# A change to a kernel

A Trainium2 kernel in raw Bass. Each change is traced through the code before it is run; then its result is given, and at the end why.

## The inputs

From the reference program:

~~~python
kernel_name = 'mk_conv_seq_d1_conv_nchw256_22ac59'
~~~

The reference program's inputs, by name, type and shape:

~~~text
x: float32 [8, 256, 56, 56]
L0_conv_xq_w: float32 [512, 128]
L0_conv_xq_b: float32 [512]
L0_conv_xk_w: float32 [512, 128]
L0_conv_xk_b: float32 [512]
L0_conv_xv_w: float32 [512, 128]
L0_conv_xv_b: float32 [512]
L0_conv_xp_w: float32 [128, 512]
L0_conv_xp_b: float32 [128]
L0_conv_rel_x: float32 [4, 3136]
L0_conv_yq_w: float32 [512, 128]
L0_conv_yq_b: float32 [512]
L0_conv_yk_w: float32 [512, 128]
L0_conv_yk_b: float32 [512]
L0_conv_yv_w: float32 [512, 128]
L0_conv_yv_b: float32 [512]
L0_conv_yp_w: float32 [128, 512]
L0_conv_yp_b: float32 [128]
L0_conv_rel_y: float32 [4, 3136]
L0_conv_cp_w: float32 [256, 256]
L0_conv_cp_b: float32 [256]
L0_conv_m1_w: float32 [512, 256]
L0_conv_m1_b: float32 [512]
L0_conv_m2_w: float32 [256, 512]
L0_conv_m2_b: float32 [256]
L0_conv_ls1: float32 [256, 1, 1]
L0_conv_ls2: float32 [256, 1, 1]
~~~

## The kernel

This version passes the check below. Parts that the changes do not touch are left out, as marked.

~~~python
from contextlib import ExitStack
import concourse.bass as bass
from concourse import mybir
F32 = mybir.dt.float32
F32R = mybir.dt.float32r
ALU = mybir.AluOpType
ACT = mybir.ActivationFunctionType
AX_X = mybir.AxisListType.X
P = 128
B, DIM, L = 8, 256, 56
HW = L * L
NH = 4
HALF = DIM // 2
HD = DIM // 2
SCALE = float(HD) ** -0.5
T = DIM // P
FT = 2 * DIM // P
SEQ = 4
BLK = 2 * SEQ * L
STEPS_IMG = L // (2 * SEQ)
STEPS = B * STEPS_IMG
LAST = STEPS - STEPS_IMG
LQ = L // NH
PAD = 64
QW = 2 * SEQ * L
NCOL = 30
C_QB, C_VB, C_PB, C_CPB, C_M1B, C_M2B, C_LS1, C_LS2 = 0, 8, 16, 18, 20, 24, 26, 28
def axial_block_kernel(nc, x, wq, wk, wv, wpT, cpT, m1T, m2T, columns, ls_rows, rel_tiled, out):
    ctx = ExitStack()
    with ctx:
        def sb(name, shape, dt=F32):
            return ctx.enter_context(nc.sbuf_tensor(name, shape, dt))
        def bank(name):
            return ctx.enter_context(nc.psum_tensor(name, [P, 512], F32))
        def sem(name):
            return ctx.enter_context(nc.semaphore(name))
        ident = sb("ident", [P, P])
        cols = sb("cols", [P, NCOL])
        ls_bc = sb("ls_bc", [P, 2, DIM])
        rel = sb("rel", [P, T, 2, 2, L])
        u_hi = sb("u_hi", [P, T, NH, P], F32R)
        u_lo = sb("u_lo", [P, T, NH, P], F32R)
        u_bias = sb("u_bias", [P, T, NH])
        o_w = sb("o_w", [P, T, NH, NH, P])
        o_bias = sb("o_bias", [P, T, NH])
        cp_hi = sb("cp_hi", [P, T, DIM], F32R)
        cp_lo = sb("cp_lo", [P, T, DIM], F32R)
        m1_hi = sb("m1_hi", [P, T, 2 * DIM], F32R)
        m1_lo = sb("m1_lo", [P, T, 2 * DIM], F32R)
        m2_hi = sb("m2_hi", [P, FT, DIM], F32R)
        m2_lo = sb("m2_lo", [P, FT, DIM], F32R)
        cp_bias = sb("cp_bias", [P, T])
        m2_bias = sb("m2_bias", [P, T])
        y_image = sb("y_image", [P, 2 * HW])
# ... lines 55 to 57 left out
        x_pad = sb("x_pad", [P, T, 2 * SEQ, PAD])
# ... lines 59 to 61 left out
        score = sb("score", [P, QW])
# ... lines 63 to 66 left out
        prob = sb("prob", [P, 8, PAD])
# ... lines 68 to 70 left out
        ax = sb("ax", [P, HW])
        ay = sb("ay", [P, 2 * HW])
# ... lines 73 to 81 left out
        y_spare = y_image[:, 0:2 * T * BLK].rearrange("p (a t n) -> p a t n", a=2, t=T)
        nets = [net[:, :, :], y_spare[:, 0]]
        cpins = [hid[:, 0:T, :], y_spare[:, 1]]
        stage = ay[:, 0:2 * 4 * NH * P].rearrange("p (b w h c) -> p b w h c", b=2, w=4, h=NH) \
            if 2 * HW >= 2 * 4 * NH * P else None
        st_q, st_k, st_v, st_p = (stage[:, :, w] for w in range(4))
        st_cp = ax[:, 0:T * DIM].rearrange("p (t o) -> p t o", t=T)
        st_m1 = ax[:, T * DIM:3 * T * DIM].rearrange("p (t o) -> p t o", t=T)
        st_m2 = hid[:, :, 0:DIM]
        ps_score = bank("ps_score")
        ps_pt = bank("ps_pt")
        ps_z = [bank("ps_z0"), bank("ps_z1")]
        ps_un = [bank("ps_un0"), bank("ps_un1")]
        ps_mlp = [bank("ps_mlp0"), bank("ps_mlp1")]
        ps_o = [ps_un[1], ps_score, ps_pt, ps_z[0]]
        weights_in = sem("weights_in")
        rel_in = sem("rel_in")
        rel_zeroed = sem("rel_zeroed")
        pads_zeroed = sem("pads_zeroed")
        ident_made = sem("ident_made")
        prep_mm = sem("prep_mm")
        prep_act = sem("prep_act")
        prep_dve = sem("prep_dve")
        y_loaded = sem("y_loaded")
        x_loaded = sem("x_loaded")
        tail_loaded = sem("tail_loaded")
# ... lines 108 to 118 left out
        added = sem("added")
# ... lines 120 to 148 left out
        x_v = x
        out_v = out
        def chunk_of(ap, c, t0, nt):
            src = ap[bass.ds(c // STEPS_IMG, 1), t0 * P:(t0 + nt) * P, bass.ds((c % STEPS_IMG) * BLK, BLK)]
            return src.rearrange("b (t p) n -> p (b t) n", p=P)
        def y_block(buf, s):
            v = buf[:, :].rearrange("p (a h w) -> p a w h", a=2, h=L)
            img, q = s // STEPS_IMG, s % STEPS_IMG
            return v[:, bass.ds(img % 2, 1), bass.ds(q * 2 * SEQ, 2 * SEQ), :].rearrange("p a w h -> p (a w) h")
        block = ctx.enter_context(nc.Block())
        @block.sync
        def _(sp):
            for b in range(T):
                for w, src in enumerate((wq, wk, wv, wpT)):
                    sp.dma_start(stage[:, b, w], src[b].rearrange("(h d) c -> d h c", d=P)).then_inc(weights_in, 16)
            sp.dma_start(st_cp, cpT.rearrange("(t p) o -> p t o", p=P)).then_inc(weights_in, 16)
            sp.dma_start(st_m1, m1T.rearrange("(t p) o -> p t o", p=P)).then_inc(weights_in, 16)
            sp.dma_start(st_m2, m2T.rearrange("(t p) o -> p t o", p=P)).then_inc(weights_in, 16)
            for q in range(STEPS_IMG):
                sp.dma_start(y_image[:, q * BLK:(q + 1) * BLK], chunk_of(x_v, q, 1, 1)[:, 0, :]).then_inc(y_loaded, 16)
            sp.dma_start(x_raw[:, :], chunk_of(x_v, 0, 0, 1)[:, 0, :]).then_inc(x_loaded, 16)
            def load_y(s):
                sp.wait_ge(xpad_made, 2 * s + 2)
                sp.wait_ge(xlo_made, 2 * s + 2)
                n = s + STEPS_IMG
                at = (n // STEPS_IMG) % 2 * HW + n % STEPS_IMG * BLK
                sp.dma_start(y_image[:, bass.ds(at, BLK)], chunk_of(x_v, n, 1, 1)[:, 0, :]).then_inc(y_loaded, 16)
            def load_x(s):
                sp.wait_ge(xpad_made, 2 * s - 1)
                sp.wait_ge(xlo_made, 2 * s - 1)
                sp.dma_start(x_raw[:, :], chunk_of(x_v, s, 0, 1)[:, 0, :]).then_inc(x_loaded, 16)
# ... lines 180 to 184 left out
            def step(s, y=False, xr=False, tail=False, out=False):
                c = s - STEPS_IMG
                if y:
                    load_y(s)
                if out:
                    store(c - 1, 0)
                if xr:
                    load_x(s + 2)
                if tail:
                    sp.wait_ge(net_made, 2 * c + 2)
                    load_tail(c + 1)
            def last_image(c, buf, more=True):
                if more:
                    sp.wait_ge(net_made, 2 * c + 4)
                    load_tail(c + 2)
                store(c, buf)
# ... lines 201 to 217 left out
            last_image(STEPS - 1, 1, more=False)
            sp.wait_ge(stored, 16 * (STEPS + 1))
        @block.tensor
        def _(pe):
            mm = nc.tensor.matmul
            pe.wait_ge(weights_in, 16 * 11)
            pe.wait_ge(rel_in, 16 * (1 + 2 * T * NH + 2))
            for b in range(T):
                if b == 1:
                    pe.wait_ge(prep_act, 1)
                    pe.wait_ge(prep_dve, 7)
                for h in range(NH):
                    mm(ps_un[0][:, h * P:(h + 1) * P], st_q[:, b, h], st_k[:, b, h], start=True, stop=True)
                    mm(ps_o[h][:, :], st_v[:, b, h], st_p[:, b].rearrange("p m o -> p (m o)"), start=True, stop=True)
                for h in range(NH):
                    mm(ps_mlp[0][:, h:h + 1], st_k[:, b, h], cols[:, C_QB + b * NH + h:C_QB + b * NH + h + 1],
                       start=True, stop=True)
                for m in range(NH):
                    last = mm(ps_mlp[1][:, 0:NH], st_p[:, b, m], cols[:, C_VB + b * NH:C_VB + (b + 1) * NH],
                              start=(m == 0), stop=(m == NH - 1))
                last.then_inc(prep_mm, 1)
            pe.sem_inc(s_done, 2)
            pe.sem_inc(z_done, 1)
            pe.sem_inc(o_done, 3)
            pe.sem_inc(cp_done, 2)
            pe.sem_inc(m1_done, 4)
            pe.sem_inc(m2_done, 2)
            pe.wait_ge(ident_made, 2)
            pe.wait_ge(pads_zeroed, 3)
            pe.wait_ge(prep_act, 2)
            pe.wait_ge(prep_dve, 21)
            def three(ps, w_hi, w_lo, a_hi, a_lo, first, last):
                mm(ps, w_lo, a_hi, start=first, stop=False)
                mm(ps, w_hi, a_lo, start=False, stop=False)
                return mm(ps, w_hi, a_hi, start=False, stop=last)
            def values_t(g, k):
                br, kk = k // 2, k % 2
                pe.wait_ge(xpad_made, g // 2 + 1 if isinstance(g, int) else 2 * ((g - k) // 4) + br + 1)
                if not isinstance(g, int) or g:
                    pe.wait_ge(z0_out, g)
# ... lines 258 to 263 left out
            def scores(g, blk, k):
                br, kk = k // 2, k % 2
                pe.wait_ge(u_out, 4 * blk + 4)
                if not isinstance(g, int) or g:
                    pe.wait_ge(added, g)
                for pair in range(2):
                    for hp in range(2):
                        for sq in range(2):
                            n = 4 * kk + 2 * pair + sq
                            at = ((pair * 2 + hp) * 2 + sq) * L
                            last = mm(ps_score[:, at:at + L],
                                      u[:, br, n, 2 * hp:2 * hp + 2, :].rearrange("p h i -> p (h i)"),
                                      x_pad[:, br, n, 0:L], start=True, stop=True)
                last.then_inc(s_done, 1)
            def probs_t(g):
                pe.wait_ge(prob_made, g + 1)
                pe.wait_ge(pthi_made, g + 1)
                pe.wait_ge(ptlo_made, g + 1)
                for n in range(4):
                    last = nc.tensor.transpose(ps_pt[:, n * P:(n + 1) * P],
                                               prob[:, 2 * n:2 * n + 2, :].rearrange("p s j -> p (s j)"),
                                               ident[:, :])
                last.then_inc(pt_done, 1)
            def weigh(g, k, more):
                pe.wait_ge(pthi_made, g + 2)
                pe.wait_ge(ptlo_made, g + 2)
                pe.wait_ge(xthi_made, g + 1)
                pe.wait_ge(xtlo_made, g + 2 if more else g + 1)
                pe.wait_ge(z1_out, g + 1)
                pe.wait_ge(z0_out, g + 1)
# ... lines 294 to 387 left out
                    if tail and k >= 2:
                        expand(c, 2 * k - 4)
                        expand(c, 2 * k - 3)
            for m in range(6):
                queries(m // 4, m // 4, m % 4, m % 2, (u_out, m - 1) if m >= 2 else None)
            values_t(0, 0)
            scores(0, 0, 0)
            step(0, first=True)
            with pe.Fori(1, STEPS_IMG) as s:
                step(s)
            step(STEPS_IMG, tail=True)
            with pe.Fori(STEPS_IMG + 1, STEPS - 1) as s:
                step(s, tail=True, out=True)
            step(STEPS - 1, tail=True, out=True, last=True)
# ... lines 402 to 404 left out
            def last_image(c, more=True):
                for t in range(FT):
                    expand(c, t, first=isinstance(c, int) and c == LAST)
                if more:
                    compress(c + 1, first=False)
                contract(c, first=not more)
# ... lines 411 to 414 left out
            last_image(STEPS - 1, more=False)
        @block.scalar
        def _(act):
            act.dma_start(cols[:, :], columns).then_inc(rel_in, 16)
            for n in range(2):
                act.dma_start(ls_bc[:, n, :], ls_rows[n:n + 1, :].to_broadcast([P, DIM])).then_inc(rel_in, 16)
            act.wait_ge(rel_zeroed, 1)
            for b in range(T):
                for h in range(NH):
                    w = 2 * L - 1
                    src = rel_tiled[b, h, L - 1:L - 1 + L * (w - 1)].rearrange("(i j) -> i j", j=w - 1)[:, 0:L]
                    for sq in range(2):
                        act.dma_start(rel[PAD * (h % 2):PAD * (h % 2) + L, b, h // 2, sq, :], src).then_inc(rel_in, 16)
            for b in range(T):
                act.wait_ge(prep_mm, b + 1)
                nc.scalar.activation(u_hi[:, b].rearrange("p h c -> p (h c)"), ps_un[0][:, :], ACT.Copy,
                                     scale=SCALE).then_inc(prep_act, 1)
                if b == 0:
                    act.wait_ge(prep_dve, 1)
            act.sem_inc(pthi_made, 1)
            act.sem_inc(cpinhi_made, 2)
            act.sem_inc(z1_out, 1)
            def query_out(m, blk, h, br, bk):
                act.wait_ge(u_done, m + 1)
                if not isinstance(m, int) or blk:
                    act.wait_ge(s_done, 2 * blk)
                nc.scalar.activation(u[:, br, :, h, 0:L], ps_un[bk][:, 0:BLK].rearrange("p (s i) -> p s i", i=L),
                                     ACT.Identity, bias=u_bias[:, br, h:h + 1]).then_inc(u_out, 1)
# ... lines 443 to 489 left out
            def hidden(c, t):
# ... lines 491 to 494 left out
                act.wait_ge(m1_done, 4 * c + t + 5)
                nc.scalar.activation(hid[:, t, :], ps_mlp[t % 2][:, 0:BLK], ACT.Gelu,
                                     bias=cols[:, C_M1B + t:C_M1B + t + 1]).then_inc(hid_made, 1)
            act.wait_ge(prep_dve, 21)
            act.wait_ge(pads_zeroed, 3)
            for m in range(6):
                query_out(m, m // 4, m % 4, m // 4, m % 2)
            exps(0)
            with act.Fori(0, STEPS_IMG) as s:
                step(s)
            with act.Fori(STEPS_IMG, STEPS - 1) as s:
                step(s, tail=True)
            step(STEPS - 1, tail=True, last=True)
            def last_image(c, buf, more=True):
                hidden(c, 0)
                hidden(c, 1)
                if more:
                    split_cpin(c + 1, 0, 1)
                    split_cpin(c + 1, 1, 1)
                hidden(c, 2)
                hidden(c, 3)
                if more:
                    split_net(c + 1, 1 - buf)
# ... lines 518 to 523 left out
            last_image(STEPS - 1, 1, more=False)
        @block.vector
        def _(dve):
            nc.vector.memset(rel[:, :, :, :, :], 0.0).then_inc(rel_zeroed, 1)
            nc.vector.memset(x_pad[:, :, :, :], 0.0).then_inc(pads_zeroed, 1)
            nc.vector.memset(u[:, :, :, :, :], 0.0).then_inc(pads_zeroed, 1)
            nc.vector.memset(prob[:, :, :], 0.0).then_inc(pads_zeroed, 1)
            dve.wait_ge(weights_in, 16 * 11)
            dve.wait_ge(rel_in, 16 * (1 + 2 * T * NH + 2))
            dve.wait_ge(prep_mm, 1)
            for b in range(T):
                if b:
                    dve.wait_ge(prep_mm, 2)
                dve.wait_ge(prep_act, b + 1)
                nc.vector.scalar_tensor_tensor(out=u_lo[:, b].rearrange("p h c -> p (h c)"), in0=ps_un[0][:, :],
                                               scalar=SCALE, in1=u_hi[:, b].rearrange("p h c -> p (h c)").bitcast(F32),
                                               op0=ALU.mult, op1=ALU.subtract).then_inc(prep_dve, 1)
                for h in range(NH):
                    nc.vector.tensor_copy(o_w[:, b, h].rearrange("p m o -> p (m o)"), ps_o[h][:, :]).then_inc(prep_dve, 1)
                nc.vector.tensor_scalar(u_bias[:, b, :], ps_mlp[0][:, 0:NH], SCALE, None, ALU.mult).then_inc(prep_dve, 1)
                nc.vector.tensor_scalar(o_bias[:, b, :], ps_mlp[1][:, 0:NH], cols[:, C_PB + b:C_PB + b + 1], None,
                                        ALU.add).then_inc(prep_dve, 1)
            for i in range(T):
                nc.vector.tensor_tensor(st_cp[:, i, :], st_cp[:, i, :], ls_bc[:, 0, :], ALU.mult)
            nc.vector.tensor_tensor(cp_bias[:, :], cols[:, C_CPB:C_CPB + T], cols[:, C_LS1:C_LS1 + T], ALU.mult)
            nc.vector.tensor_tensor(m2_bias[:, :], cols[:, C_M2B:C_M2B + T], cols[:, C_LS2:C_LS2 + T], ALU.mult)
            for i in range(FT):
                last = nc.vector.tensor_tensor(st_m2[:, i, :], st_m2[:, i, :], ls_bc[:, 1, :], ALU.mult)
            last.then_inc(prep_dve, 1)
            nc.vector.tensor_copy(m1_hi[:, :, :].rearrange("p t o -> p (t o)"),
                                  st_m1.rearrange("p t o -> p (t o)")).then_inc(prep_dve, 1)
            dve.wait_ge(prep_dve, 15)
            nc.vector.tensor_copy(m2_hi[:, :, :], st_m2).then_inc(prep_dve, 1)
            nc.vector.tensor_copy(cp_hi[:, :, :], st_cp).then_inc(prep_dve, 1)
            dve.wait_ge(prep_dve, 16)
            nc.vector.tensor_tensor(m1_lo[:, :, :].rearrange("p t o -> p (t o)"), st_m1.rearrange("p t o -> p (t o)"),
                                    m1_hi[:, :, :].rearrange("p t o -> p (t o)").bitcast(F32),
                                    ALU.subtract).then_inc(prep_dve, 1)
            dve.wait_ge(prep_dve, 17)
            nc.vector.tensor_tensor(m2_lo[:, :, :], st_m2, m2_hi[:, :, :].bitcast(F32),
                                    ALU.subtract).then_inc(prep_dve, 1)
            dve.wait_ge(prep_dve, 18)
            nc.vector.tensor_tensor(cp_lo[:, :, :], st_cp, cp_hi[:, :, :].bitcast(F32),
                                    ALU.subtract).then_inc(prep_dve, 1)
            dve.wait_ge(prep_dve, 21)
            dve.wait_ge(pads_zeroed, 3)
            dve.sem_inc(z0_out, 1)
            dve.sem_inc(o_out, 3)
            dve.sem_inc(hidhi_made, 2)
# ... lines 573 to 576 left out
            def split_hi(blk, s, br):
                if br == 0:
                    dve.wait_ge(x_loaded, 16 * s + 16)
                    src = x_raw[:, :].rearrange("p (s i) -> p s i", i=L)
                else:
                    dve.wait_ge(y_loaded, 16 * STEPS_IMG * (s // STEPS_IMG + 1))
                    src = y_block(y_image, s)
                if not isinstance(blk, int) or blk >= 2:
                    dve.wait_ge(u_done, 4 * blk - 4)
                nc.vector.tensor_scalar(x_hi[:, br, :].rearrange("p (s i) -> p s i", i=L), src, 1.0, None,
                                        ALU.mult).then_inc(xhi_made, 1)
            def pad(blk, s, br):
                src = x_raw[:, :].rearrange("p (s i) -> p s i", i=L) if br == 0 else y_block(y_image, s)
                if not isinstance(blk, int) or blk >= 2:
                    dve.wait_ge(s_done, 2 * blk)
                    dve.wait_ge(xt_done, 2 * blk - 2)
                nc.vector.tensor_scalar(x_pad[:, br, :, 0:L], src, 1.0, None, ALU.mult).then_inc(xpad_made, 1)
            def softmax_a(g, k):
                br = k // 2
                dve.wait_ge(s_done, g + 3)
                if not isinstance(g, int) or g:
                    dve.wait_ge(exped, g)
                nc.vector.tensor_tensor(score[:, :].rearrange("p (a n) -> p a n", a=2),
                                        ps_score[:, 0:QW].rearrange("p (a n) -> p a n", a=2),
                                        rel[:, br].rearrange("p h s j -> p (h s j)").unsqueeze(1)
                                        .to_broadcast([P, 2, QW // 2]), ALU.add).then_inc(added, 1)
                rows = score[:, :].rearrange("p (n j) -> p n j", j=L)
                dve.wait_ge(added, g + 1)
                nc.vector.tensor_reduce(row_max[:, :], rows, AX_X, ALU.max).then_inc(maxed, 1)
                dve.wait_ge(maxed, g + 1)
                nc.vector.tensor_tensor(rows, rows, row_max[:, :].unsqueeze(2).to_broadcast([P, 8, L]),
                                        ALU.subtract).then_inc(shifted, 1)
            def softmax_b(g):
                dve.wait_ge(exped, g + 1)
                nc.vector.tensor_reduce(row_sum[:, :], expd[:, :].rearrange("p (n j) -> p n j", j=L), AX_X,
                                        ALU.add).then_inc(summed, 1)
                dve.wait_ge(summed, g + 1)
                if not isinstance(g, int) or g:
                    dve.wait_ge(prob_made, g)
                nc.vector.reciprocal(row_rec[:, :], row_sum[:, :]).then_inc(inverted, 1)
            def values_out(g, k):
                dve.wait_ge(xt_done, g + 1)
                if not isinstance(g, int) or g:
                    dve.wait_ge(z_done, g)
                nc.vector.tensor_copy(xt_hi[:, k % 2].rearrange("p a c -> p (a c)"),
                                      ps_z[0][:, 0:2 * P]).then_inc(xthi_made, 1)
                dve.wait_ge(xthi_made, g + 1)
                nc.vector.tensor_tensor(xt_lo[:, k % 2].rearrange("p a c -> p (a c)"), ps_z[0][:, 0:2 * P],
                                        xt_hi[:, k % 2].rearrange("p a c -> p (a c)").bitcast(F32),
                                        ALU.subtract).then_inc(xtlo_made, 1)
# ... lines 627 to 633 left out
            def attention_out(g, s, br, half, tail):
                dve.wait_ge(o_done, g + 2)
                src = ps_un[half][:, 0:BLK // 2].rearrange("p (n s i) -> p n s i", n=2, i=LQ)
                if br == 0:
                    if tail:
                        dve.wait_ge(cpin_x_made, s - STEPS_IMG + 1)
                    dst = ax[:, bass.ds(s % STEPS_IMG * BLK, BLK)].rearrange("p (s n i) -> p n s i", n=NH, i=LQ)
                else:
                    dst = y_block(ay, s).rearrange("p s (n i) -> p n s i", n=NH)
                heads = slice(2 * half, 2 * half + 2)
                bias = o_bias[:, br, heads].unsqueeze(2).unsqueeze(3).to_broadcast([P, 2, 2 * SEQ, LQ])
                nc.vector.tensor_tensor(dst[:, heads], src, bias, ALU.add).then_inc(o_out, 1)
            def normalise(g):
                dve.wait_ge(inverted, g + 1)
                if not isinstance(g, int) or g:
                    dve.wait_ge(pt_done, g)
                nc.vector.tensor_tensor(prob[:, :, 0:L], expd[:, :].rearrange("p (n j) -> p n j", j=L),
                                        row_rec[:, :].unsqueeze(2).to_broadcast([P, 8, L]),
                                        ALU.mult).then_inc(prob_made, 1)
            def step(s, tail=False, out=False, first=False, last=False):
                c = s - STEPS_IMG
                for k in range(4):
# ... lines 656 to 661 left out
                        split_hidden_hi(c - 1, 2)
                    if tail and k == 3:
                        split_hidden_hi(c, 0)
                    if more:
                        softmax_a(g + 1, (k + 1) % 4)
                    if k < 2 and not first:
                        attention_out(g, s - 1, 1, k, tail)
                    if k >= 2:
                        attention_out(g, s, 0, k - 2, tail)
                    if tail and k == 1:
                        add_input_y(c)
                    if more:
                        softmax_b(g + 1)
                        normalise(g + 1)
                    if not last:
                        if k % 2 == 0:
# ... lines 678 to 680 left out
                    if out and k == 0:
                        add_out(c - 1, 0)
                    if tail and k == 1:
                        split_cpin_y(c)
                        add_net(c, 0, 16 * c + 16)
                    if tail and k == 3:
                        split_hidden_lo(c)
# ... lines 688 to 694 left out
            def split_cpin_y(c, buf=0):
                dve.wait_ge(cp_done, 2 * c + 2)
                dve.wait_ge(cpinhi_made, 2 * c + 4)
                nc.vector.tensor_tensor(cpin_lo[:, 1, :], cpins[buf][:, 1, :], cpin_hi[:, 1, :].bitcast(F32),
                                        ALU.subtract).then_inc(cpinlo_y_made, 1)
# ... lines 700 to 707 left out
            def split_hidden_hi(c, t):
                dve.wait_ge(m2_done, 2 * c + 2)
                dve.wait_ge(hid_made, 4 * c + t + 2)
                nc.vector.tensor_copy(hid_hi[:, t:t + 2, :].rearrange("p t n -> p (t n)"),
                                      hid[:, t:t + 2, :].rearrange("p t n -> p (t n)")).then_inc(hidhi_made, 1)
# ... lines 713 to 718 left out
            def add_out(c, buf):
                for t in range(T):
                    dve.wait_ge(m2_done, 2 * c + t + 3)
                    nc.vector.scalar_tensor_tensor(out=nets[buf][:, t, :], in0=ps_mlp[t][:, 0:BLK],
                                                   scalar=m2_bias[:, t:t + 1], in1=nets[buf][:, t, :],
                                                   op0=ALU.add, op1=ALU.add).then_inc(out_made, 1)
            for b in range(T):
                split_hi(b, 0, b)
                pad(b, 0, b)
            values_out(0, 0)
            softmax_a(0, 0)
            softmax_b(0)
            normalise(0)
            step(0, first=True)
            with dve.Fori(1, STEPS_IMG) as s:
                step(s)
            step(STEPS_IMG, tail=True)
# ... lines 736 to 738 left out
            def last_image(c, buf, more=True):
                if more:
                    add_input_y(c + 1, 1)
                split_hidden_hi(c, 0)
                if more:
                    split_cpin_y(c + 1, 1)
                split_hidden_lo(c)
                split_hidden_hi(c, 2)
                if more:
                    add_net(c + 1, 1 - buf, 16 * c + 16)
                add_out(c, buf)
# ... lines 750 to 761 left out
        def _(pool):
            nc.gpsimd.memset(ident[:, :], 0.0).then_inc(ident_made, 1)
            pool.wait_ge(ident_made, 1)
            nc.gpsimd.affine_select(out=ident[:, :], in_=ident[:, :], compare_op=ALU.not_equal, fill=1.0, base=0,
                                    pattern=[[-1, P]], channel_multiplier=1).then_inc(ident_made, 1)
            pool.wait_ge(pads_zeroed, 3)
            def split_lo(blk, s, br):
                pool.wait_ge(xhi_made, blk + 1)
                pool.wait_ge(ident_made, 2)
                src = x_raw[:, :].rearrange("p (s i) -> p s i", i=L) if br == 0 else y_block(y_image, s)
                nc.gpsimd.tensor_tensor(x_lo[:, br, :].rearrange("p (s i) -> p s i", i=L), src,
                                        x_hi[:, br, :].rearrange("p (s i) -> p s i", i=L).bitcast(F32),
                                        ALU.subtract).then_inc(xlo_made, 1)
# ... lines 775 to 813 left out
            pool.sem_inc(hidlo_b_made, 1)
            for b in range(T):
                split_lo(b, 0, b)
            with pool.Fori(0, STEPS_IMG) as s:
                step(s)
            step(STEPS_IMG, tail=True)
            with pool.Fori(STEPS_IMG + 1, STEPS - 1) as s:
                step(s, tail=True, out=True)
            step(STEPS - 1, tail=True, out=True, last=True)
            def last_image(c, buf, more=True):
                if more:
                    add_input_x(c + 1, 1)
                    split_cpin_x(c + 1, 1)
                split_hidden(c)
                if more:
                    split_net(c + 1, 1 - buf)
# ... lines 830 to 837 left out
def kernel(**inputs):
# ... lines 839 to 848 left out
    arrays = {
# ... lines 850 to 859 left out
        "rel_tiled": np.tile(rel_rows, (1, 1, L)),
# ... lines 861 to 863 left out
    args = [nc.dram_tensor(k, v.shape, mybir.dt.from_np(v.dtype), kind="ExternalInput").ap() for k, v in arrays.items()]
    o = nc.dram_tensor("out", (B, DIM, HW), F32, kind="ExternalOutput").ap()
# ... lines 866 to 869 left out
~~~

## The check

Each version is built for the chip and then run in the instruction-level simulator with its race detector on. The run must end, and the outputs must be finite and agree with the reference within bounds. A version can fail by a data race, a semaphore race, a deadlock, NaN or inf, wrong values, a read of memory that it has not written, or a refusal by the build. The simulator fills memory that was never written with NaN and refuses most reads of bytes that still belong to an earlier tile. The race detector takes semaphore waits and drains, with what follows from them, as order. Queue order serves between TensorE's matmuls and transposes, except in the row-tile case below; on another engine it does not order a compute instruction's write after an earlier compute instruction's read, whatever the distance. It also counts as data races, when nothing orders them, two engines on one PSUM bank and 32-partition quadrant, reads included; two matmuls from different row tiles of one tiling mode into one bank and quadrant; and two Pool instructions in which different Q7 cores both read or both write the same 16 partitions, the cores being counted from each operand's start partition. A wait on an engine's compute instruction covers its earlier compute instructions. Most reads of SBUF or PSUM bytes last written under another tensor's name are refused, padding included.

## Change 1, to the kernel above

~~~diff
--- before.py
+++ after.py
@@ -37,7 +37,7 @@
         ident = sb("ident", [P, P])
         cols = sb("cols", [P, NCOL])
         ls_bc = sb("ls_bc", [P, 2, DIM])
-        rel = sb("rel", [P, T, 2, 2, L])
+        rel = sb("rel", [P, T, 2, L])
         u_hi = sb("u_hi", [P, T, NH, P], F32R)
         u_lo = sb("u_lo", [P, T, NH, P], F32R)
         u_bias = sb("u_bias", [P, T, NH])
@@ -82,26 +82,37 @@
         y_spare = y_image[:, 0:2 * T * BLK].rearrange("p (a t n) -> p a t n", a=2, t=T)
         nets = [net[:, :, :], y_spare[:, 0]]
         cpins = [hid[:, 0:T, :], y_spare[:, 1]]
-        stage = ay[:, 0:2 * 4 * NH * P].rearrange("p (b w h c) -> p b w h c", b=2, w=4, h=NH) \
-            if 2 * HW >= 2 * 4 * NH * P else None
+        stage = ay[:, 0:T * 4 * NH * P].rearrange("p (b w h c) -> p b w h c", b=T, w=4, h=NH)
         st_q, st_k, st_v, st_p = (stage[:, :, w] for w in range(4))
-        st_cp = ax[:, 0:T * DIM].rearrange("p (t o) -> p t o", t=T)
-        st_m1 = ax[:, T * DIM:3 * T * DIM].rearrange("p (t o) -> p t o", t=T)
+        spare = ay[:, T * 4 * NH * P:T * 4 * NH * P + 3 * T * DIM]
+        st_cp = spare[:, 0:T * DIM].rearrange("p (t o) -> p t o", t=T)
+        st_m1 = spare[:, T * DIM:3 * T * DIM].rearrange("p (t o) -> p t o", t=T)
         st_m2 = hid[:, :, 0:DIM]
         ps_score = bank("ps_score")
         ps_pt = bank("ps_pt")
         ps_z = [bank("ps_z0"), bank("ps_z1")]
         ps_un = [bank("ps_un0"), bank("ps_un1")]
         ps_mlp = [bank("ps_mlp0"), bank("ps_mlp1")]
-        ps_o = [ps_un[1], ps_score, ps_pt, ps_z[0]]
-        weights_in = sem("weights_in")
+        ps_o = [ps_z[1], ps_mlp[1], ps_pt, ps_mlp[0]]
+        vectors_in = sem("vectors_in")
+        qk_in = sem("qk_in")
+        vp_in = sem("vp_in")
         rel_in = sem("rel_in")
+        mlp_in = sem("mlp_in")
         rel_zeroed = sem("rel_zeroed")
         pads_zeroed = sem("pads_zeroed")
         ident_made = sem("ident_made")
-        prep_mm = sem("prep_mm")
-        prep_act = sem("prep_act")
-        prep_dve = sem("prep_dve")
+        u_prep = sem("u_prep")
+        o_prep = sem("o_prep")
+        uhi_prep = sem("uhi_prep")
+        ulo_prep = sem("ulo_prep")
+        obias_prep = sem("obias_prep")
+        o_even_prep = sem("o_even_prep")
+        o_odd_prep = sem("o_odd_prep")
+        bias_prep = sem("bias_prep")
+        mlp_scaled = sem("mlp_scaled")
+        mlp_hi_prep = sem("mlp_hi_prep")
+        mlp_lo_prep = sem("mlp_lo_prep")
         y_loaded = sem("y_loaded")
         x_loaded = sem("x_loaded")
         tail_loaded = sem("tail_loaded")
@@ -158,15 +169,19 @@
         block = ctx.enter_context(nc.Block())
         @block.sync
         def _(sp):
-            for b in range(T):
-                for w, src in enumerate((wq, wk, wv, wpT)):
-                    sp.dma_start(stage[:, b, w], src[b].rearrange("(h d) c -> d h c", d=P)).then_inc(weights_in, 16)
-            sp.dma_start(st_cp, cpT.rearrange("(t p) o -> p t o", p=P)).then_inc(weights_in, 16)
-            sp.dma_start(st_m1, m1T.rearrange("(t p) o -> p t o", p=P)).then_inc(weights_in, 16)
-            sp.dma_start(st_m2, m2T.rearrange("(t p) o -> p t o", p=P)).then_inc(weights_in, 16)
-            for q in range(STEPS_IMG):
-                sp.dma_start(y_image[:, q * BLK:(q + 1) * BLK], chunk_of(x_v, q, 1, 1)[:, 0, :]).then_inc(y_loaded, 16)
+            def load_weights(b, ws, sem_in):
+                for w in ws:
+                    src = (wq, wk, wv, wpT)[w]
+                    sp.dma_start(stage[:, b, w], src[b].rearrange("(h d) c -> d h c", d=P)).then_inc(sem_in, 16)
+            load_weights(0, (0, 1), qk_in)
             sp.dma_start(x_raw[:, :], chunk_of(x_v, 0, 0, 1)[:, 0, :]).then_inc(x_loaded, 16)
+            load_weights(1, (0, 1), qk_in)
+            sp.dma_start(y_image[:, 0:HW], x_v[0, P:2 * P, :]).then_inc(y_loaded, 16)
+            load_weights(0, (2, 3), vp_in)
+            load_weights(1, (2, 3), vp_in)
+            sp.dma_start(st_cp, cpT.rearrange("(t p) o -> p t o", p=P)).then_inc(mlp_in, 16)
+            sp.dma_start(st_m2, m2T.rearrange("(t p) o -> p t o", p=P)).then_inc(mlp_in, 16)
+            sp.dma_start(st_m1, m1T.rearrange("(t p) o -> p t o", p=P)).then_inc(mlp_in, 16)
             def load_y(s):
                 sp.wait_ge(xpad_made, 2 * s + 2)
                 sp.wait_ge(xlo_made, 2 * s + 2)
@@ -220,32 +235,38 @@
         @block.tensor
         def _(pe):
             mm = nc.tensor.matmul
-            pe.wait_ge(weights_in, 16 * 11)
-            pe.wait_ge(rel_in, 16 * (1 + 2 * T * NH + 2))
+            pe.wait_ge(vectors_in, 16)
             for b in range(T):
-                if b == 1:
-                    pe.wait_ge(prep_act, 1)
-                    pe.wait_ge(prep_dve, 7)
+                pe.wait_ge(qk_in, 32 * (b + 1))
                 for h in range(NH):
-                    mm(ps_un[0][:, h * P:(h + 1) * P], st_q[:, b, h], st_k[:, b, h], start=True, stop=True)
-                    mm(ps_o[h][:, :], st_v[:, b, h], st_p[:, b].rearrange("p m o -> p (m o)"), start=True, stop=True)
+                    mm(ps_un[b][:, h * P:(h + 1) * P], st_q[:, b, h], st_k[:, b, h], start=True, stop=True)
                 for h in range(NH):
-                    mm(ps_mlp[0][:, h:h + 1], st_k[:, b, h], cols[:, C_QB + b * NH + h:C_QB + b * NH + h + 1],
-                       start=True, stop=True)
-                for m in range(NH):
-                    last = mm(ps_mlp[1][:, 0:NH], st_p[:, b, m], cols[:, C_VB + b * NH:C_VB + (b + 1) * NH],
-                              start=(m == 0), stop=(m == NH - 1))
-                last.then_inc(prep_mm, 1)
+                    n = b * NH + h
+                    last = mm(ps_mlp[0][:, n:n + 1], st_k[:, b, h], cols[:, C_QB + n:C_QB + n + 1],
+                              start=True, stop=True)
+                last.then_inc(u_prep, 1)
+            def output_weights():
+                pe.wait_ge(vp_in, 64)
+                for b in range(T):
+                    for m in range(NH):
+                        last = mm(ps_mlp[0][:, (T + b) * NH:(T + b + 1) * NH], st_p[:, b, m],
+                                  cols[:, C_VB + b * NH:C_VB + (b + 1) * NH], start=(m == 0), stop=(m == NH - 1))
+                last.then_inc(o_prep, 1)
+                for b in range(T):
+                    for h in range(NH):
+                        if h == NH - 1 and b == 0:
+                            pe.wait_ge(ulo_prep, 4)
+                            pe.wait_ge(obias_prep, T)
+                        if b:
+                            pe.wait_ge(o_odd_prep if h % 2 else o_even_prep, h // 2 + 1)
+                        mm(ps_o[h][:, :], st_v[:, b, h], st_p[:, b].rearrange("p m o -> p (m o)"),
+                           start=True, stop=True).then_inc(o_prep, 1)
             pe.sem_inc(s_done, 2)
             pe.sem_inc(z_done, 1)
             pe.sem_inc(o_done, 3)
             pe.sem_inc(cp_done, 2)
             pe.sem_inc(m1_done, 4)
             pe.sem_inc(m2_done, 2)
-            pe.wait_ge(ident_made, 2)
-            pe.wait_ge(pads_zeroed, 3)
-            pe.wait_ge(prep_act, 2)
-            pe.wait_ge(prep_dve, 21)
             def three(ps, w_hi, w_lo, a_hi, a_lo, first, last):
                 mm(ps, w_lo, a_hi, start=first, stop=False)
                 mm(ps, w_hi, a_lo, start=False, stop=False)
@@ -270,7 +291,7 @@
                     for hp in range(2):
                         for sq in range(2):
                             n = 4 * kk + 2 * pair + sq
-                            at = ((pair * 2 + hp) * 2 + sq) * L
+                            at = ((hp * 2 + pair) * 2 + sq) * L
                             last = mm(ps_score[:, at:at + L],
                                       u[:, br, n, 2 * hp:2 * hp + 2, :].rearrange("p h i -> p (h i)"),
                                       x_pad[:, br, n, 0:L], start=True, stop=True)
@@ -280,8 +301,10 @@
                 pe.wait_ge(pthi_made, g + 1)
                 pe.wait_ge(ptlo_made, g + 1)
                 for n in range(4):
+                    pair, hp = n // 2, n % 2
+                    rows = slice(4 * hp + 2 * pair, 4 * hp + 2 * pair + 2)
                     last = nc.tensor.transpose(ps_pt[:, n * P:(n + 1) * P],
-                                               prob[:, 2 * n:2 * n + 2, :].rearrange("p s j -> p (s j)"),
+                                               prob[:, rows, :].rearrange("p s j -> p (s j)"),
                                                ident[:, :])
                 last.then_inc(pt_done, 1)
             def weigh(g, k, more):
@@ -388,13 +411,26 @@
                     if tail and k >= 2:
                         expand(c, 2 * k - 4)
                         expand(c, 2 * k - 3)
-            for m in range(6):
+            def first_queries(m):
                 queries(m // 4, m // 4, m % 4, m % 2, (u_out, m - 1) if m >= 2 else None)
+            pe.wait_ge(uhi_prep, T)
+            pe.wait_ge(ulo_prep, 2 * T)
+            for m in range(NH):
+                first_queries(m)
+            pe.wait_ge(ident_made, 2)
+            pe.wait_ge(pads_zeroed, 3)
             values_t(0, 0)
             scores(0, 0, 0)
+            output_weights()
+            first_queries(NH)
+            first_queries(NH + 1)
+            pe.wait_ge(o_even_prep, 2 * T)
+            pe.wait_ge(o_odd_prep, 2 * T)
             step(0, first=True)
             with pe.Fori(1, STEPS_IMG) as s:
                 step(s)
+            pe.wait_ge(mlp_hi_prep, 3)
+            pe.wait_ge(mlp_lo_prep, 3)
             step(STEPS_IMG, tail=True)
             with pe.Fori(STEPS_IMG + 1, STEPS - 1) as s:
                 step(s, tail=True, out=True)
@@ -415,22 +451,19 @@
             last_image(STEPS - 1, more=False)
         @block.scalar
         def _(act):
-            act.dma_start(cols[:, :], columns).then_inc(rel_in, 16)
-            for n in range(2):
-                act.dma_start(ls_bc[:, n, :], ls_rows[n:n + 1, :].to_broadcast([P, DIM])).then_inc(rel_in, 16)
+            act.dma_start(cols[:, :], columns).then_inc(vectors_in, 16)
             act.wait_ge(rel_zeroed, 1)
             for b in range(T):
                 for h in range(NH):
                     w = 2 * L - 1
                     src = rel_tiled[b, h, L - 1:L - 1 + L * (w - 1)].rearrange("(i j) -> i j", j=w - 1)[:, 0:L]
-                    for sq in range(2):
-                        act.dma_start(rel[PAD * (h % 2):PAD * (h % 2) + L, b, h // 2, sq, :], src).then_inc(rel_in, 16)
+                    act.dma_start(rel[PAD * (h % 2):PAD * (h % 2) + L, b, h // 2, :], src).then_inc(rel_in, 16)
+            for n in range(2):
+                act.dma_start(ls_bc[:, n, :], ls_rows[n:n + 1, :].to_broadcast([P, DIM])).then_inc(mlp_in, 16)
             for b in range(T):
-                act.wait_ge(prep_mm, b + 1)
-                nc.scalar.activation(u_hi[:, b].rearrange("p h c -> p (h c)"), ps_un[0][:, :], ACT.Copy,
-                                     scale=SCALE).then_inc(prep_act, 1)
-                if b == 0:
-                    act.wait_ge(prep_dve, 1)
+                act.wait_ge(u_prep, b + 1)
+                nc.scalar.activation(u_hi[:, b].rearrange("p h c -> p (h c)"), ps_un[b][:, :], ACT.Copy,
+                                     scale=SCALE).then_inc(uhi_prep, 1)
             act.sem_inc(pthi_made, 1)
             act.sem_inc(cpinhi_made, 2)
             act.sem_inc(z1_out, 1)
@@ -495,11 +528,19 @@
                 act.wait_ge(m1_done, 4 * c + t + 5)
                 nc.scalar.activation(hid[:, t, :], ps_mlp[t % 2][:, 0:BLK], ACT.Gelu,
                                      bias=cols[:, C_M1B + t:C_M1B + t + 1]).then_inc(hid_made, 1)
-            act.wait_ge(prep_dve, 21)
+            act.wait_ge(ulo_prep, 2 * T)
             act.wait_ge(pads_zeroed, 3)
-            for m in range(6):
-                query_out(m, m // 4, m % 4, m // 4, m % 2)
+            for m in range(NH):
+                query_out(m, 0, m, 0, m % 2)
             exps(0)
+            for b in range(T):
+                for h in (1, 3):
+                    act.wait_ge(o_prep, 2 + NH * b + h)
+                    nc.scalar.activation(o_w[:, b, h].rearrange("p m o -> p (m o)"), ps_o[h][:, :],
+                                         ACT.Copy).then_inc(o_odd_prep, 1)
+            for m in (NH, NH + 1):
+                query_out(m, 1, m % NH, 1, m % 2)
+            act.wait_ge(bias_prep, 2)
             with act.Fori(0, STEPS_IMG) as s:
                 step(s)
             with act.Fori(STEPS_IMG, STEPS - 1) as s:
@@ -524,49 +565,10 @@
             last_image(STEPS - 1, 1, more=False)
         @block.vector
         def _(dve):
-            nc.vector.memset(rel[:, :, :, :, :], 0.0).then_inc(rel_zeroed, 1)
-            nc.vector.memset(x_pad[:, :, :, :], 0.0).then_inc(pads_zeroed, 1)
-            nc.vector.memset(u[:, :, :, :, :], 0.0).then_inc(pads_zeroed, 1)
-            nc.vector.memset(prob[:, :, :], 0.0).then_inc(pads_zeroed, 1)
-            dve.wait_ge(weights_in, 16 * 11)
-            dve.wait_ge(rel_in, 16 * (1 + 2 * T * NH + 2))
-            dve.wait_ge(prep_mm, 1)
-            for b in range(T):
-                if b:
-                    dve.wait_ge(prep_mm, 2)
-                dve.wait_ge(prep_act, b + 1)
-                nc.vector.scalar_tensor_tensor(out=u_lo[:, b].rearrange("p h c -> p (h c)"), in0=ps_un[0][:, :],
-                                               scalar=SCALE, in1=u_hi[:, b].rearrange("p h c -> p (h c)").bitcast(F32),
-                                               op0=ALU.mult, op1=ALU.subtract).then_inc(prep_dve, 1)
-                for h in range(NH):
-                    nc.vector.tensor_copy(o_w[:, b, h].rearrange("p m o -> p (m o)"), ps_o[h][:, :]).then_inc(prep_dve, 1)
-                nc.vector.tensor_scalar(u_bias[:, b, :], ps_mlp[0][:, 0:NH], SCALE, None, ALU.mult).then_inc(prep_dve, 1)
-                nc.vector.tensor_scalar(o_bias[:, b, :], ps_mlp[1][:, 0:NH], cols[:, C_PB + b:C_PB + b + 1], None,
-                                        ALU.add).then_inc(prep_dve, 1)
-            for i in range(T):
-                nc.vector.tensor_tensor(st_cp[:, i, :], st_cp[:, i, :], ls_bc[:, 0, :], ALU.mult)
-            nc.vector.tensor_tensor(cp_bias[:, :], cols[:, C_CPB:C_CPB + T], cols[:, C_LS1:C_LS1 + T], ALU.mult)
-            nc.vector.tensor_tensor(m2_bias[:, :], cols[:, C_M2B:C_M2B + T], cols[:, C_LS2:C_LS2 + T], ALU.mult)
-            for i in range(FT):
-                last = nc.vector.tensor_tensor(st_m2[:, i, :], st_m2[:, i, :], ls_bc[:, 1, :], ALU.mult)
-            last.then_inc(prep_dve, 1)
-            nc.vector.tensor_copy(m1_hi[:, :, :].rearrange("p t o -> p (t o)"),
-                                  st_m1.rearrange("p t o -> p (t o)")).then_inc(prep_dve, 1)
-            dve.wait_ge(prep_dve, 15)
-            nc.vector.tensor_copy(m2_hi[:, :, :], st_m2).then_inc(prep_dve, 1)
-            nc.vector.tensor_copy(cp_hi[:, :, :], st_cp).then_inc(prep_dve, 1)
-            dve.wait_ge(prep_dve, 16)
-            nc.vector.tensor_tensor(m1_lo[:, :, :].rearrange("p t o -> p (t o)"), st_m1.rearrange("p t o -> p (t o)"),
-                                    m1_hi[:, :, :].rearrange("p t o -> p (t o)").bitcast(F32),
-                                    ALU.subtract).then_inc(prep_dve, 1)
-            dve.wait_ge(prep_dve, 17)
-            nc.vector.tensor_tensor(m2_lo[:, :, :], st_m2, m2_hi[:, :, :].bitcast(F32),
-                                    ALU.subtract).then_inc(prep_dve, 1)
-            dve.wait_ge(prep_dve, 18)
-            nc.vector.tensor_tensor(cp_lo[:, :, :], st_cp, cp_hi[:, :, :].bitcast(F32),
-                                    ALU.subtract).then_inc(prep_dve, 1)
-            dve.wait_ge(prep_dve, 21)
-            dve.wait_ge(pads_zeroed, 3)
+            nc.vector.memset(rel[:, :, :, :], 0.0).then_inc(rel_zeroed, 1)
+            nc.vector.memset(x_pad[:, :, :, L:PAD], 0.0).then_inc(pads_zeroed, 1)
+            nc.vector.memset(u[:, :, :, :, L:PAD].rearrange("p b n h j -> p (b n h) j"), 0.0).then_inc(pads_zeroed, 1)
+            nc.vector.memset(prob[:, :, L:PAD], 0.0).then_inc(pads_zeroed, 1)
             dve.sem_inc(z0_out, 1)
             dve.sem_inc(o_out, 3)
             dve.sem_inc(hidhi_made, 2)
@@ -579,7 +581,7 @@
                     dve.wait_ge(x_loaded, 16 * s + 16)
                     src = x_raw[:, :].rearrange("p (s i) -> p s i", i=L)
                 else:
-                    dve.wait_ge(y_loaded, 16 * STEPS_IMG * (s // STEPS_IMG + 1))
+                    dve.wait_ge(y_loaded, 16 * (STEPS_IMG * (s // STEPS_IMG) + 1))
                     src = y_block(y_image, s)
                 if not isinstance(blk, int) or blk >= 2:
                     dve.wait_ge(u_done, 4 * blk - 4)
@@ -591,22 +593,24 @@
                     dve.wait_ge(s_done, 2 * blk)
                     dve.wait_ge(xt_done, 2 * blk - 2)
                 nc.vector.tensor_scalar(x_pad[:, br, :, 0:L], src, 1.0, None, ALU.mult).then_inc(xpad_made, 1)
-            def softmax_a(g, k):
+            def softmax_a(g, k, between=None):
                 br = k // 2
                 dve.wait_ge(s_done, g + 3)
                 if not isinstance(g, int) or g:
                     dve.wait_ge(exped, g)
-                nc.vector.tensor_tensor(score[:, :].rearrange("p (a n) -> p a n", a=2),
-                                        ps_score[:, 0:QW].rearrange("p (a n) -> p a n", a=2),
-                                        rel[:, br].rearrange("p h s j -> p (h s j)").unsqueeze(1)
-                                        .to_broadcast([P, 2, QW // 2]), ALU.add).then_inc(added, 1)
+                nc.vector.tensor_tensor(score[:, :].rearrange("p (h n j) -> p h n j", h=2, j=L),
+                                        ps_score[:, 0:QW].rearrange("p (h n j) -> p h n j", h=2, j=L),
+                                        rel[:, br].unsqueeze(2).to_broadcast([P, 2, SEQ, L]),
+                                        ALU.add).then_inc(added, 1)
+                if between:
+                    between()
                 rows = score[:, :].rearrange("p (n j) -> p n j", j=L)
                 dve.wait_ge(added, g + 1)
                 nc.vector.tensor_reduce(row_max[:, :], rows, AX_X, ALU.max).then_inc(maxed, 1)
                 dve.wait_ge(maxed, g + 1)
                 nc.vector.tensor_tensor(rows, rows, row_max[:, :].unsqueeze(2).to_broadcast([P, 8, L]),
                                         ALU.subtract).then_inc(shifted, 1)
-            def softmax_b(g):
+            def softmax_b(g, between=None):
                 dve.wait_ge(exped, g + 1)
                 nc.vector.tensor_reduce(row_sum[:, :], expd[:, :].rearrange("p (n j) -> p n j", j=L), AX_X,
                                         ALU.add).then_inc(summed, 1)
@@ -614,6 +618,8 @@
                 if not isinstance(g, int) or g:
                     dve.wait_ge(prob_made, g)
                 nc.vector.reciprocal(row_rec[:, :], row_sum[:, :]).then_inc(inverted, 1)
+                if between:
+                    between()
             def values_out(g, k):
                 dve.wait_ge(xt_done, g + 1)
                 if not isinstance(g, int) or g:
@@ -662,16 +668,20 @@
                         split_hidden_hi(c - 1, 2)
                     if tail and k == 3:
                         split_hidden_hi(c, 0)
+                    def projected():
+                        if k >= 2:
+                            attention_out(g, s, 0, k - 2, tail)
+                        elif not first:
+                            attention_out(g, s - 1, 1, k, tail)
+                    early = out and k == 0
                     if more:
-                        softmax_a(g + 1, (k + 1) % 4)
-                    if k < 2 and not first:
-                        attention_out(g, s - 1, 1, k, tail)
-                    if k >= 2:
-                        attention_out(g, s, 0, k - 2, tail)
+                        softmax_a(g + 1, (k + 1) % 4, projected if early else None)
+                    if not early:
+                        projected()
                     if tail and k == 1:
                         add_input_y(c)
                     if more:
-                        softmax_b(g + 1)
+                        softmax_b(g + 1, (lambda: split_cpin_y(c)) if tail and k == 1 else None)
                         normalise(g + 1)
                     if not last:
                         if k % 2 == 0:
@@ -681,7 +691,6 @@
                     if out and k == 0:
                         add_out(c - 1, 0)
                     if tail and k == 1:
-                        split_cpin_y(c)
                         add_net(c, 0, 16 * c + 16)
                     if tail and k == 3:
                         split_hidden_lo(c)
@@ -722,13 +731,42 @@
                     nc.vector.scalar_tensor_tensor(out=nets[buf][:, t, :], in0=ps_mlp[t][:, 0:BLK],
                                                    scalar=m2_bias[:, t:t + 1], in1=nets[buf][:, t, :],
                                                    op0=ALU.add, op1=ALU.add).then_inc(out_made, 1)
+            def output_weights_out(b, h):
+                dve.wait_ge(o_prep, 2 + NH * b + h)
+                nc.vector.tensor_copy(o_w[:, b, h].rearrange("p m o -> p (m o)"),
+                                      ps_o[h][:, :]).then_inc(o_even_prep, 1)
+            split_hi(0, 0, 0)
+            pad(0, 0, 0)
             for b in range(T):
-                split_hi(b, 0, b)
-                pad(b, 0, b)
+                dve.wait_ge(u_prep, b + 1)
+                dve.wait_ge(uhi_prep, b + 1)
+                nc.vector.scalar_tensor_tensor(out=u_lo[:, b].rearrange("p h c -> p (h c)"), in0=ps_un[b][:, :],
+                                               scalar=SCALE, in1=u_hi[:, b].rearrange("p h c -> p (h c)").bitcast(F32),
+                                               op0=ALU.mult, op1=ALU.subtract).then_inc(ulo_prep, 1)
+                nc.vector.tensor_scalar(u_bias[:, b, :], ps_mlp[0][:, b * NH:(b + 1) * NH], SCALE, None,
+                                        ALU.mult).then_inc(ulo_prep, 1)
+            dve.wait_ge(vectors_in, 16)
+            nc.vector.tensor_tensor(cp_bias[:, :], cols[:, C_CPB:C_CPB + T], cols[:, C_LS1:C_LS1 + T],
+                                    ALU.mult).then_inc(bias_prep, 1)
+            nc.vector.tensor_tensor(m2_bias[:, :], cols[:, C_M2B:C_M2B + T], cols[:, C_LS2:C_LS2 + T],
+                                    ALU.mult).then_inc(bias_prep, 1)
             values_out(0, 0)
+            dve.wait_ge(rel_in, 16 * T * NH)
             softmax_a(0, 0)
+            dve.wait_ge(o_prep, 1)
+            for b in range(T):
+                nc.vector.tensor_scalar(o_bias[:, b, :], ps_mlp[0][:, (T + b) * NH:(T + b + 1) * NH],
+                                        cols[:, C_PB + b:C_PB + b + 1], None, ALU.add).then_inc(obias_prep, 1)
+            output_weights_out(0, 0)
             softmax_b(0)
             normalise(0)
+            split_hi(1, 0, 1)
+            pad(1, 0, 1)
+            output_weights_out(0, 2)
+            output_weights_out(1, 0)
+            output_weights_out(1, 2)
+            dve.wait_ge(obias_prep, T)
+            dve.wait_ge(bias_prep, 2)
             step(0, first=True)
             with dve.Fori(1, STEPS_IMG) as s:
                 step(s)
@@ -764,7 +802,21 @@
             pool.wait_ge(ident_made, 1)
             nc.gpsimd.affine_select(out=ident[:, :], in_=ident[:, :], compare_op=ALU.not_equal, fill=1.0, base=0,
                                     pattern=[[-1, P]], channel_multiplier=1).then_inc(ident_made, 1)
-            pool.wait_ge(pads_zeroed, 3)
+            def scale_mlp():
+                pool.wait_ge(mlp_in, 16 * 5)
+                for n, w in enumerate((st_cp, st_m2)):
+                    tiles = w.shape[1]
+                    nc.gpsimd.tensor_tensor(w, w, ls_bc[:, n, :].unsqueeze(1).to_broadcast([P, tiles, DIM]),
+                                            ALU.mult).then_inc(mlp_scaled, 1)
+            def split_mlp():
+                pool.wait_ge(mlp_scaled, 2)
+                parts = ((st_cp, cp_hi, cp_lo), (st_m1, m1_hi, m1_lo), (st_m2, m2_hi, m2_lo))
+                for w, hi, lo in parts:
+                    nc.gpsimd.tensor_copy(hi[:, :, :], w).then_inc(mlp_hi_prep, 1)
+                for n, (w, hi, lo) in enumerate(parts):
+                    pool.wait_ge(mlp_hi_prep, n + 1)
+                    nc.gpsimd.tensor_tensor(lo[:, :, :], w, hi[:, :, :].bitcast(F32),
+                                            ALU.subtract).then_inc(mlp_lo_prep, 1)
             def split_lo(blk, s, br):
                 pool.wait_ge(xhi_made, blk + 1)
                 pool.wait_ge(ident_made, 2)
@@ -814,7 +866,10 @@
             pool.sem_inc(hidlo_b_made, 1)
             for b in range(T):
                 split_lo(b, 0, b)
-            with pool.Fori(0, STEPS_IMG) as s:
+            scale_mlp()
+            step(0)
+            split_mlp()
+            with pool.Fori(1, STEPS_IMG) as s:
                 step(s)
             step(STEPS_IMG, tail=True)
             with pool.Fori(STEPS_IMG + 1, STEPS - 1) as s:
~~~

### Trace

**1. The diff, hunk by hunk.**
- `rel` loses its `sq` axis: `[P, T, 2, L]`.
- `st_cp` and `st_m1` move from `ax` to `ay[:, 4096:5632]`; `ps_o` becomes `[ps_z[1], ps_mlp[1], ps_pt, ps_mlp[0]]`; `weights_in` and `prep_*` are split into new semaphores.
- SP: wq and wk of both b increment `qk_in`, wv and wpT `vp_in`, three MLP loads `mlp_in`; the first `y_image` load becomes one DMA.
- PE preamble: waits `vectors_in`, `qk_in`; writes `ps_un[b]` and `ps_mlp[0]` columns 0 to 7; new `output_weights()`; the old waits removed.
- `scores`: offset `at` swaps `pair` and `hp`.
- `probs_t`: rows of `prob` re-indexed.
- PE start: new order, waits on `uhi_prep`, `ulo_prep`, `o_*_prep`, `mlp_*_prep`.
- ACT: `cols` on `vectors_in`, 8 `rel` DMAs, `ls_bc` on `mlp_in`, reads `ps_un[b]`; copies of odd `ps_o`.
- DVE: the memsets of `x_pad`, `u` and `prob` shrink to pad columns; weight preparation moves; `y_loaded` count changes; `softmax_a` and `softmax_b` gain `between`.
- Pool: `scale_mlp`, `split_mlp`; step 0 peeled; the `pads_zeroed` wait removed.

**2. `qk_in`.** SP issues, with no wait between them:
- `load_weights(0, (0, 1), qk_in)`: wq[0] and wk[0], 16 each;
- the `x_raw` load on `x_loaded`;
- `load_weights(1, (0, 1), qk_in)`: wq[1] and wk[1], 16 each.

The total is 64. PE runs `pe.wait_ge(qk_in, 32 * (b + 1))`: 32 for b = 0, 64 for b = 1. Does 32 prove that wq[0] and wk[0] have landed? All four DMAs can be in flight together, each onto 128 partitions. The Trainium skill, "DMA: Bandwidth & Descriptors", states that completion is not FIFO per issuing engine, and that with two DMAs in flight on one semaphore the later one's early engine completions can fill the count before the earlier one has landed. So 32 can be made of wq[0] plus wq[1], or of parts of all four. No SP wait orders the b = 1 loads after the b = 0 loads or after the PE wait. The wait at 32 is one that different increments can meet, and it guards the reads of `st_q[:, 0, h]` and `st_k[:, 0, h]`. It is the second PE instruction. The wait at 64 is the full count and is sound.

**3. Other load semaphores.**
- `vectors_in`: one DMA, waits at 16.
- `vp_in`: four DMAs, `pe.wait_ge(vp_in, 64)`, the full count.
- `rel_in`: T·NH = 8 DMAs, wait `16 * T * NH` = 128.
- `mlp_in`: 3 from SP and 2 from ACT, wait `16 * 5` = 80.

Each of these waits equals its total.

**4. `y_loaded`.** The first image now adds 16, and each `load_y` adds 16. `16 * (STEPS_IMG * (s // STEPS_IMG) + 1)` gives 16 for s = 0 to 6, 128 = 16 + 7·16 for s = 7, and 16·50 = 800 for s = 55. Can `load_y(0)` meet the wait at 16? It first waits `xpad_made >= 2`, raised by `pad(1, 0, 1)`, which DVE issues after `split_hi(1, 0, 1)` has passed that wait. That line closes it.

**5. `ps_mlp[0]` in the preamble.** PE for b = 0 writes columns 0 to 3 and raises `u_prep` to 1. For b = 1 it writes columns 4 to 7 after only `qk_in >= 64`; the old `pe.wait_ge(prep_dve, 7)` is gone. DVE for b = 0 waits `u_prep >= 1` and `uhi_prep >= 1`, then reads `ps_mlp[0][:, 0:4]` for `u_bias[:, 0, :]`. Is that read ordered against PE's b = 1 writes? `uhi_prep` = 1 follows only from `u_prep >= 1`. PE's next wait on DVE, `pe.wait_ge(ulo_prep, 2 * T)`, comes after those writes. Both touch all 128 partitions of one bank. The Trainium skill, "PSUM — Partial Sum Buffer", states that disjoint columns of the same bank and quadrant still collide. This is a data race, reached after the wait of step 2 has passed, eight matmuls, one activation and one DVE instruction.

**6. `ps_un[b]`.** ACT reads bank b after `u_prep >= b + 1`; DVE reads it after `uhi_prep >= b + 1`, so the two readers are ordered. `first_queries` reuses both banks after `uhi_prep >= 2` and `ulo_prep >= 4`. The `scalar_tensor_tensor` has one PSUM input, which is legal.

**7. `output_weights`.** `o_prep` counts 1 for the bias sums, then 2 + 4b + h: 2 to 5 for b = 0 and 6 to 9 for b = 1, matching both readers' waits. The bias matmuls write `ps_mlp[0]` columns 8 to 15 after PE's wait `ulo_prep >= 4`. `ps_o[3]` is `ps_mlp[0]`, overwritten at b = 0, h = 3 after `obias_prep >= 2`. For b = 1 the waits are even 1, odd 1, even 2, odd 2, matching copies (0,0), (0,1), (0,2), (0,3). Is there a cycle? DVE's (0,2) copy follows `softmax_b(0)`, which needs `exps(0)`; ACT runs that before its `o_prep` waits. `first_queries(4)` needs `split_hi(1, 0, 1)`, which DVE issues before (0,2). The printed lines show no cycle; `queries`, `exps` and `values_t` are partly left out.

**8. Score layout.** The block index is now 4·hp + 2·pair + sq, so h = hp is outermost and n = 4 = `SEQ`, and 2·4·56 = 448 = `QW`. `rel[:, br]` is `[P, 2, L]` indexed by h // 2 = hp, broadcast over n. In `probs_t`, n = 1 gives pair 0, hp 1, rows 4:6, which is block (hp 1, pair 0); the old order put the same block in slot n = 2·pair + hp = 1. `ps_pt` keeps its layout.

**9. Shrunk memsets.** Columns 0:56 of `x_pad[:, 0]` are written by `pad(0, 0, 0)`, of `u[:, 0]` by four `query_out` calls over all 8 sequences, and of `prob` by `normalise`. `scores(0, 0, 0)` waits `u_out >= 4`, and PE waits `pads_zeroed >= 3` for columns 56:64. The memsets and the later writes are disjoint, so the waits removed from DVE and Pool cost nothing there.

**10. Staging in `ay`.** The end, 5632, is below 2·HW = 6272. `attention_out` with br = 1 for step 0 writes `y_block(ay, 0)`, a = 0, offsets below 3136, the area of `stage`, during step 1 and behind `o_done`. a = 1 (3136 to 6272) is first written for s = 7, after PE passes `mlp_lo_prep >= 3` ahead of `step(STEPS_IMG)`. `st_m2` in `hid` is first overwritten with other data in tail steps. Pool's `step` is left out.

**11. Moved DVE calls.** `projected` inside `softmax_a` reads `ps_un`, not `score`. `split_cpin_y(c)` still follows `add_input_y(c)`, and its waits are unchanged. Whether its producers precede it on ACT and PE lies in lines left out.

**12. Weighing.** Two faults follow from printed lines. The wait `qk_in >= 32` is ambiguous on every schedule and stands before any matmul. The `ps_mlp[0]` bank conflict is also unordered, but it lies downstream of that wait. The version is expected to fail first by the semaphore race on `qk_in`, with the bank conflict as the second candidate.

Verdict before the run: it fails with a semaphore race (chance of passing: 3 in 100).

### Result

The version failed with a semaphore race.

~~~text
SemaphoreRace: PE (I-379) waits for semaphore $101 qk_in >= 32, which can be met by SP (I-52) (incremented it to 16), SP (I-53) (incremented it to 32) and also by SP (I-55) (incremented it to 48), SP (I-56) (incremented it to 64): on hardware the wait may pass after either.
~~~

## Trying a fix

Steps 2 and 5. The message names step 2's wait: I-52 and I-53 carry the b = 0 loads, I-55 and I-56 the b = 1 loads, all on `qk_in`. Each b needs its own semaphore. Step 5's `ps_mlp[0]` conflict needs a separate bank per b, or a wait.

~~~diff
--- before.py
+++ after.py
@@ -96,5 +96,5 @@
         ps_o = [ps_z[1], ps_mlp[1], ps_pt, ps_mlp[0]]
         vectors_in = sem("vectors_in")
-        qk_in = sem("qk_in")
+        qk_in = [sem("qk_in0"), sem("qk_in1")]
         vp_in = sem("vp_in")
         rel_in = sem("rel_in")
@@ -174,7 +174,7 @@
                     src = (wq, wk, wv, wpT)[w]
                     sp.dma_start(stage[:, b, w], src[b].rearrange("(h d) c -> d h c", d=P)).then_inc(sem_in, 16)
-            load_weights(0, (0, 1), qk_in)
+            load_weights(0, (0, 1), qk_in[0])
             sp.dma_start(x_raw[:, :], chunk_of(x_v, 0, 0, 1)[:, 0, :]).then_inc(x_loaded, 16)
-            load_weights(1, (0, 1), qk_in)
+            load_weights(1, (0, 1), qk_in[1])
             sp.dma_start(y_image[:, 0:HW], x_v[0, P:2 * P, :]).then_inc(y_loaded, 16)
             load_weights(0, (2, 3), vp_in)
@@ -238,10 +238,10 @@
             pe.wait_ge(vectors_in, 16)
             for b in range(T):
-                pe.wait_ge(qk_in, 32 * (b + 1))
+                pe.wait_ge(qk_in[b], 32)
                 for h in range(NH):
                     mm(ps_un[b][:, h * P:(h + 1) * P], st_q[:, b, h], st_k[:, b, h], start=True, stop=True)
                 for h in range(NH):
                     n = b * NH + h
-                    last = mm(ps_mlp[0][:, n:n + 1], st_k[:, b, h], cols[:, C_QB + n:C_QB + n + 1],
+                    last = mm(ps_mlp[b][:, n:n + 1], st_k[:, b, h], cols[:, C_QB + n:C_QB + n + 1],
                               start=True, stop=True)
                 last.then_inc(u_prep, 1)
@@ -744,5 +744,5 @@
                                                scalar=SCALE, in1=u_hi[:, b].rearrange("p h c -> p (h c)").bitcast(F32),
                                                op0=ALU.mult, op1=ALU.subtract).then_inc(ulo_prep, 1)
-                nc.vector.tensor_scalar(u_bias[:, b, :], ps_mlp[0][:, b * NH:(b + 1) * NH], SCALE, None,
+                nc.vector.tensor_scalar(u_bias[:, b, :], ps_mlp[b][:, b * NH:(b + 1) * NH], SCALE, None,
                                         ALU.mult).then_inc(ulo_prep, 1)
             dve.wait_ge(vectors_in, 16)
~~~

Each `qk_in` semaphore now totals 32, the value waited for, so no other load can fill it. The b = 1 bias products use `ps_mlp[1]`, which PE reuses only after `ulo_prep >= 4`, hence after DVE's reads. The cost is one more semaphore. The main risk is a further race or an ordering fault in the left-out parts of `queries`, `exps` or the steps, which the first failure may have hidden. Chance of passing: 73 in 100.

The patched version passed the check.

The pass confirms the two repairs together; neither was run alone, and the patched version was not run on a chip. Both are cures: each `qk_in` wait now asks for its semaphore's total, and PE's b = 1 bias products leave the bank that DVE reads for b = 0. The patch costs one more semaphore and keeps the staged start and the overlap, with no added wait. The waits on `vectors_in`, `vp_in`, `rel_in` and `mlp_in` already equal their totals. Those on `x_loaded` and `y_loaded` do not, but there `load_x` and `load_y` first wait for `xpad_made`, which orders the loads that a wait does not count after that wait or after the increments it counts.

## Why change 1 failed

The rule comes from the Trainium skill, "DMA: Bandwidth & Descriptors": completion is not FIFO per issuing engine, and a later DMA's early engine completions can fill a shared count. The page reports stale partitions from this on trn2, so a chip is exposed too. The original kernel also put these loads on one semaphore, but waited for the total, `pe.wait_ge(weights_in, 16 * 11)`: 8 + 3 DMAs.

The trace in hindsight. Step 2 decided it: four loads in flight and a wait at 32 of 64.

The second fault, step 5's unordered PE write and DVE read on `ps_mlp[0]`, is not reported in the message, and no run of a version that repairs only `qk_in` is shown.

Steps 7, 10 and 11 rested partly on left-out lines (`queries`, `exps`, `values_t`, Pool's `step`, the producers for `split_cpin_y`). The patched version leaves that order of calls as it is, so its pass settles those doubts for the checked run, in the simulator only.

To carry over. When a change splits one wait for all loads into staged waits, compare each wait value with the count that the semaphore can reach through every DMA that is ordered neither after that wait nor after the increments it counts. A value below that count can be cured by waiting for the full count, by one semaphore per group, or by a wait by the issuing engine between the groups that gives such an order.
